# A change to a kernel

A Trainium2 kernel in raw Bass. Each change is traced through the code before it is run; then its result is given, and at the end why.

## The inputs

From the reference program:

~~~python
kernel_name = 'mk_macaron_d1_jaxref_r8_71fec9'
~~~

The reference program's inputs, by name, type and shape:

~~~text
L0_attn_x: float32 [4, 1024, 128]
L0_attn_norm1_scale: float32 [128]
L0_attn_norm2_scale: float32 [128]
L0_attn_Wq: float32 [128, 128]
L0_attn_bq: float32 [128]
L0_attn_Wk: float32 [128, 128]
L0_attn_bk: float32 [128]
L0_attn_Wv: float32 [128, 128]
L0_attn_bv: float32 [128]
L0_attn_Wg: float32 [128, 128]
L0_attn_bg: float32 [128]
L0_attn_Wo: float32 [128, 128]
L0_attn_bo: float32 [128]
L0_attn_router_W: float32 [128, 8]
L0_attn_router_b: float32 [8]
L0_attn_W1: float32 [8, 128, 512]
L0_attn_b1: float32 [8, 512]
L0_attn_W2: float32 [8, 512, 128]
L0_attn_b2: float32 [8, 128]
L0_ffn_router_w: float32 [16, 128]
L0_ffn_gate_up_w: float32 [16, 128, 256]
L0_ffn_down_w: float32 [16, 128, 128]
L0_ffn_shared_gate_w: float32 [256, 128]
L0_ffn_shared_up_w: float32 [256, 128]
L0_ffn_shared_down_w: float32 [128, 256]
~~~

## The kernel

This version passes the check below. Parts that the changes do not touch are left out, as marked.

~~~python
from contextlib import ExitStack
import numpy as np
import concourse.bass as bass
from concourse import mybir
P = 128
D = 128
BATCH = 4
SEQ_TILES = 8
TILES = BATCH * SEQ_TILES
TOKENS = TILES * P
LN_EPS = 1e-5
RSQRT_GUESS = float(0x5F3759DF)
FFN_EXPERTS = 16
FFN_HID = 128
SHARED = 256
FFN_TILES = 2 * TOKENS // P + FFN_EXPERTS - 1
PAIRS = (FFN_TILES + 1) // 2
MOE_EXPERTS = 8
MOE_HID = 512
HID_CHUNKS = MOE_HID // P
CAPACITY = int(1.25 * (TOKENS / MOE_EXPERTS))
CAP_TILES = CAPACITY // P
MOE_TILES = MOE_EXPERTS * CAP_TILES
MOE_ROWS = MOE_TILES * P
assert CAP_TILES * P == CAPACITY
HEADS = 16
DK = D // HEADS
CHUNK = 64
HOT, SIDE = 16, 2
# ... lines 30 to 35 stand in the diff
GROUPS = 2 * BATCH + 1
ROW = D + 2
BLOCKS = TILES + 1
BIAS_COLS = 5 * D
DEN_EPS = 1e-6
# ... lines 41 to 47 left out
CONST_WIDTHS = dict(
    ident=P, rev=FFN_EXPERTS, minus_half=2 * BATCH, with_eps=2 * BATCH,
    restart=FFN_EXPERTS * TILES, part=1, ones=FFN_EXPERTS,
    expert_base=MOE_EXPERTS, empty_row=MOE_TILES,
    lead=FFN_EXPERTS, expert_row=FFN_EXPERTS, restart9=FFN_EXPERTS * GROUPS, codes=2 * TILES, spare_row=2 * PAIRS, own_row=2 * PAIRS, headmask=D, headcol=HEADS, cos=SEQ_TILES * DK, sin=SEQ_TILES * DK,
# ... lines 53 to 62 left out
def token_numbers():
    b, j = np.divmod(np.arange(TILES), SEQ_TILES)
    return (SEQ_TILES * np.arange(P)[:, None] + j[None]) * BATCH + b[None]
def constants():
    p = np.arange(P)
    c = {}
    c["ident"] = np.eye(P)
# ... lines 70 to 74 left out
    c["part"] = p[:, None]
# ... lines 76 to 78 left out
    c["expert_row"] = np.tile(P * BLOCKS * np.arange(FFN_EXPERTS), (P, 1))
    c["restart9"] = np.tile((np.arange(FFN_EXPERTS * GROUPS) % GROUPS) != 0, (P, 1))
# ... lines 81 to 85 left out
    angle = (np.arange(SEQ_TILES * P, dtype=np.float32)[:, None] * inv[None]).astype(np.float32)
    cos = np.cos(angle).reshape(SEQ_TILES, P, half).transpose(1, 0, 2)
    sin = np.sin(angle).reshape(SEQ_TILES, P, half).transpose(1, 0, 2)
# ... lines 89 to 119 left out
    def sem(self, name):
        Scope.sems.append(self.nc.alloc_semaphore(f"{self.tag}_{name}"))
        return Scope.sems[-1]
# ... lines 123 to 129 left out
def load_first(sp, core, w, x):
# ... lines 131 to 141 left out
    for j in range(2, SEQ_TILES):
# ... lines 143 to 190 left out
        link(nc.vector.tensor_reduce(tops[k], values, axis=AX, op=ALU.max))
        link(nc.vector.tensor_tensor(same, values, by_row(tops[k]), ALU.is_equal))
        link(nc.vector.tensor_tensor(same, same, rank, ALU.mult))
        link(nc.vector.tensor_reduce(first, same, axis=AX, op=ALU.max))
# ... lines 195 to 198 left out
    def __init__(self, s, rows, back_slot, gates, depth=2):
        self.rows, self.back_slot, self.gates, self.depth = rows, back_slot, gates, depth
# ... lines 201 to 225 left out
    def __init__(self, s, rows, gates, depth, given=()):
# ... lines 227 to 250 left out
class ExpertRows:
    def __init__(self, s, ring):
        self.ring = ring
        self.rows = [s.sb(f"rows{k}", [P, 2, ROW]) for k in range(ring)]
        self.arrived = [s.sem(f"arrived{k}") for k in range(ring)]
    def width(self, pair):
        return min(2, FFN_TILES - 2 * pair)
    def load(self, sp, core, i, sides=(0, 1)):
        for h in sides[0:self.width(i)]:
            n = sp.value_load(core.tile_block[0:1, 2 * i + h:2 * i + h + 1], min_val=0, max_val=FFN_EXPERTS * BLOCKS - 1)
            sp.dma_start(self.rows[i % self.ring][:, h, :], core.expert_rows[bass.ds(n * P, P), :]).then_inc(self.arrived[i % self.ring], 16)
DOWN_PARTS = (range(0, 1), range(1, 2), range(2, BATCH))
def shared_down_of(nc, core, hid, down_ps, batches=range(BATCH)):
# ... lines 264 to 268 left out
class SharedUnits:
    def __init__(self, s, gate, up, banks=None):
        self.gate, self.up = gate, up
        self.gate_ps, self.up_ps = banks or [[s.ps(f"{name}_ps{k}") for k in range(2)] for name in ("gate", "up")]
        self.gate_done, self.up_done, self.kept = s.sem("unit_gate_done"), s.sem("unit_up_done"), s.sem("unit_kept")
    def product(self, nc, pe, core, n, first):
        j, h = divmod(n, 2)
        if n - first >= 2:
            pe.wait_ge(self.kept, n - first - 1)
# ... lines 278 to 281 left out
    def keep(self, nc, act, n, first):
# ... lines 283 to 285 left out
        nc.scalar.activation(self.up[:, n, :], self.up_ps[n % 2][:], ACT.Copy).then_inc(self.kept, 1)
def idle_products(nc, core, bank, count):
    for _ in range(count):
        nc.tensor.matmul(bank[:, 0:P * SIDE], core.ones16[:], core.const16[:, P:P + P * SIDE], start=True, stop=True, skip_group_check=True)
# ... lines 290 to 292 left out
def ffn_front(nc, core, tag, combine=None, load=None, shared=None):
    S = SEQ_TILES
# ... lines 295 to 297 left out
    with Scope(nc, tag) as s, nc.Block(no_gpsimd_drain=True) as block:
# ... lines 299 to 307 left out
        t_ps = [s.ps(f"t{k}") for k in range(2)]
        logits_ps = [s.ps(f"logits_ps{k}") for k in range(2)]
        units = SharedUnits(s, *shared) if shared else None
        stats_ready, scale_ready, pool_step, vec_step = (s.sem(n) for n in ("stats_ready", "scale_ready", "pool_step", "vec_step"))
        norm_ready, turned, turn_copied, logits_done, logits_read = (
            s.sem(n) for n in ("norm_ready", "turned", "turn_copied", "logits_done", "logits_read"))
# ... lines 314 to 319 left out
        rows = core.norm_rows.rearrange("(p j b) d -> j p b d", p=P, j=S)
        @block.sync
        def _(sp):
# ... lines 323 to 327 left out
            for j in range(S):
# ... lines 329 to 331 left out
                sp.dma_start(rows[j], norm[j % ring][:]).then_inc(stored[j % ring], 16)
# ... lines 333 to 353 left out
        def _(act):
# ... lines 355 to 363 left out
            def copy_turned(j):
                act.wait_ge(turned, j + 1)
                nc.scalar.activation(core.norm_t[:, j, :], t_ps[j % 2][:], ACT.Copy).then_inc(turn_copied, 1)
# ... lines 367 to 421 left out
        def _(pe):
            pe.wait_ge(core.const_loaded, 16)
            def turn(j):
                pe.wait_ge(norm_ready, j + 1)
                if j >= 2:
                    pe.wait_ge(turn_copied, j - 1)
                for b in range(BATCH):
                    last = nc.tensor.transpose(t_ps[j % 2][:, b * P:(b + 1) * P], norm[j % ring][:, b, :], core.c("ident"))
                last.then_inc(turned, 1)
            def route(j):
                pe.wait_ge(turn_copied, j + 1)
# ... lines 433 to 447 left out
def rank(nc, core, tag, pick, experts, tiles, capacity=None, load=None, shared=None):
# ... lines 449 to 451 left out
    with Scope(nc, tag) as s, nc.Block(no_gpsimd_drain=True) as block:
        both = s.sb("both", [P, experts, TILES], F16)
        upto = s.sb("upto", [P, experts, TILES])
# ... lines 455 to 474 left out
        whose = s.sb("whose", [P, 1])
# ... lines 476 to 481 left out
        units = SharedUnits(s, *shared) if shared else None
# ... lines 483 to 511 left out
        def _(vec):
            link = Linked(vec, vec_step)
            nc.vector.tensor_tensor(both[:], by_expert(pick[0]), by_expert(pick[1]), ALU.add).then_inc(both_ready, 1)
# ... lines 515 to 517 left out
            else:
                nc.vector.tensor_tensor(apart[:], core.tops[:, 1, :], core.tops[:, 0, :], ALU.subtract).then_inc(apart_ready, 1)
# ... lines 520 to 530 left out
            if capacity is None:
# ... lines 532 to 538 left out
                nc.vector.tensor_scalar(base[0:tiles, :], ends[0:tiles, :], core.c("part")[0:tiles, :], None,
                                        ALU.is_le, ALU.add, accum_out=whose[0:tiles, :]).then_inc(whose_ready, 1)
# ... lines 541 to 590 left out
        def _(pe):
# ... lines 592 to 597 left out
            nc.tensor.matmul(total_ps[:, 0:cells], core.ones16[:], flat(both[:]), start=True, stop=True).then_inc(counted, 1)
# ... lines 599 to 603 left out
                nc.tensor.matmul(whose_ps[0:1, 0:tiles], whose[0:tiles, :], core.c("ident")[0:tiles, 0:tiles],
                                 start=True, stop=True).then_inc(whose_turned, 1)
# ... lines 606 to 619 left out
def ffn_experts(nc, core, tag, shared=None, load=None):
    ring = 4
    width = lambda pair: min(2, FFN_TILES - 2 * pair)
    with Scope(nc, tag) as s, nc.Block(no_gpsimd_drain=True) as block:
        rows = [s.sb(f"rows{k}", [P, 2, D]) for k in range(ring)]
# ... lines 625 to 627 left out
        hid_t = [s.sb(f"hid_t{k}", [P, 2 * P]) for k in range(2)]
        out = [s.sb(f"out{k}", [P, 2, D]) for k in range(2)]
        t_ps, down_ps = s.ps("t_ps"), s.ps("down_ps")
        gu_ps = [s.ps(f"gu_ps{k}", [P, 2, 2 * FFN_HID]) for k in range(2)]
        ht_ps = [s.ps(f"ht_ps{k}") for k in range(2)]
# ... lines 633 to 635 left out
        turned, turn_copied, gu_done, silu_done, hid_ready = (
            s.sem(n) for n in ("turned", "turn_copied", "gu_done", "silu_done", "hid_ready"))
        hid_turned, hid_copied, out_done, out_copied = (
            s.sem(n) for n in ("hid_turned", "hid_copied", "out_done", "out_copied"))
        shared_ready, shared_done, x_updated = s.sem("shared_ready"), s.sem("shared_done"), s.sem("x_updated")
        units = SharedUnits(s, *shared, banks=(ht_ps, out_ps)) if shared else None
# ... lines 642 to 654 left out
        def _(pe):
# ... lines 656 to 659 left out
            for i in range(PAIRS + 3):
                if i < PAIRS:
# ... lines 662 to 664 left out
                    pe.wait_ge(arrived[i % ring], 32 * (i // ring) + 16 * width(i))
                    if i >= 1:
                        pe.wait_ge(turn_copied, i)
                    for h in range(width(i)):
                        last = nc.tensor.transpose(t_ps[:, h * P:(h + 1) * P], rows[i % ring][:, h, :], core.c("ident"))
                    last.then_inc(turned, 1)
                q = i - 1
                if 0 <= q < PAIRS:
                    pe.wait_ge(turn_copied, q + 1)
# ... lines 674 to 678 left out
                if 0 <= q < PAIRS:
                    pe.wait_ge(hid_ready, q + 1)
                    if shared and q == 0:
                        pe.wait_ge(units.kept, UNITS - RANK_UNITS)
                    for h in range(width(q)):
                        last = nc.tensor.transpose(ht_ps[q % 2][:, h * P:(h + 1) * P], hid[q % 2][:, h, :], core.c("ident"))
                    last.then_inc(hid_turned, 1)
                q = i - 3
                if 0 <= q < PAIRS:
                    pe.wait_ge(hid_copied, q + 1)
# ... lines 689 to 693 left out
                    last.then_inc(out_done, 1)
                j, part = divmod(i - 3, 4)
                if shared and i >= 3 and j < SEQ_TILES and part < len(DOWN_PARTS):
                    if part == 0:
                        pe.wait_ge(shared_ready, j + 1)
                        if j >= 1:
                            pe.wait_ge(x_updated, j)
# ... lines 701 to 704 left out
        def _(act):
            for n in range(RANK_UNITS, UNITS if shared else 0):
                units.keep(nc, act, n, RANK_UNITS)
            for i in range(PAIRS + 3):
                if i < PAIRS:
# ... lines 710 to 712 left out
                    nc.scalar.activation(rows_t[i % 2][:, 0:width(i) * P], t_ps[:, 0:width(i) * P], ACT.Copy).then_inc(turn_copied, 1)
                q = i - 1
                if 0 <= q < PAIRS:
# ... lines 716 to 718 left out
                    nc.scalar.activation(gate[q % 2][:, 0:width(q), :], gu_ps[q % 2][:, 0:width(q), 0:FFN_HID], ACT.Silu).then_inc(silu_done, 1)
                q = i - 3
                if 0 <= q < PAIRS:
                    act.wait_ge(out_done, q + 1)
# ... lines 723 to 727 left out
        def _(vec):
            for i in range(PAIRS + 2):
                q = i - 1
                if 0 <= q < PAIRS:
                    vec.wait_ge(silu_done, q + 1)
                    if q >= 2:
                        vec.wait_ge(hid_turned, q - 1)
                    nc.vector.tensor_tensor(hid[q % 2][:, 0:width(q), :], gate[q % 2][:, 0:width(q), :],
                                            gu_ps[q % 2][:, 0:width(q), FFN_HID:], ALU.mult).then_inc(hid_ready, 1)
                q = i - 2
                if 0 <= q < PAIRS:
                    vec.wait_ge(hid_turned, q + 1)
                    if q >= 2:
                        vec.wait_ge(out_done, q - 1)
                    nc.vector.tensor_copy(hid_t[q % 2][:, 0:width(q) * P], ht_ps[q % 2][:, 0:width(q) * P]).then_inc(hid_copied, 1)
                if shared and i % 4 == 1 and i // 4 < SEQ_TILES:
                    if i == 1:
                        vec.wait_ge(units.kept, UNITS - RANK_UNITS)
                    both = [part[:, i // 4 * 2:i // 4 * 2 + 2, :] for part in shared]
                    nc.vector.tensor_tensor(both[0], both[0], both[1], ALU.mult).then_inc(shared_ready, 1)
                if shared and i % 4 == 2 and 1 <= i // 4 <= SEQ_TILES:
# ... lines 749 to 751 left out
                    nc.vector.scalar_tensor_tensor(xj, down_ps[:].rearrange("p (b d) -> p b d", d=D), 0.5, xj, ALU.mult, ALU.add
                                                   ).then_inc(x_updated, 1)
        @block.sync
        def _(sp):
            for q in range(PAIRS):
                sp.wait_ge(out_copied, q + 1)
                sp.dma_start(stores[:, 2 * q:2 * q + width(q), :], out[q % 2][:, 0:width(q), :]).then_inc(stored[q % 2], 16)
                if load and q % 4 == 2 and q // 4 < SEQ_TILES:
                    sp.wait_ge(shared_ready, q // 4 + 1)
# ... lines 761 to 785 left out
def attention(nc, core, tag, combine):
    S = SEQ_TILES
# ... lines 788 to 795 left out
    with Scope(nc, tag) as s, nc.Block(no_gpsimd_drain=True) as block:
# ... lines 797 to 839 left out
        rows = core.moe_rows[:, 0:D].rearrange("(p j b) d -> j p b d", p=P, j=S)
# ... lines 841 to 844 left out
        def _(sp):
            for j in range(S):
                sp.wait_ge(sig["r2_ready"], j + 1)
                sp.dma_start(rows[j], r2[j % 2][:]).then_inc(r2_stored[j % 2], 16)
# ... lines 849 to 1071 left out
                    last = nc.tensor.transpose(ring.bank(what, j)[:, b * P:(b + 1) * P], src(b), core.c("ident"))
# ... lines 1073 to 1174 left out
def moe_experts(nc, core, tag, back):
# ... lines 1176 to 1180 left out
    with Scope(nc, tag) as s, nc.Block(no_gpsimd_drain=True) as block:
        rows = [s.sb(f"rows{k}", [P, CAP_TILES, ROW2]) for k in range(2)]
# ... lines 1183 to 1189 left out
        t_ps = [s.ps(f"t_ps{k}") for k in range(2)]
        hid_ps = [s.ps(f"hid_ps{k}") for k in range(4)]
        out_ps = [s.ps(f"out_ps{k}") for k in range(2)]
        arrived = [[s.sem(f"arrived{k}_{part}") for part in range(2)] for k in range(2)]
        stored = [s.sem(f"stored{k}") for k in range(2)]
        turned, turn_copied, hid_done, gelu_done, out_done, out_kept, returned, out_copied = (
            s.sem(n) for n in ("turned", "turn_copied", "hid_done", "gelu_done", "out_done", "out_kept", "returned", "out_copied"))
        gate_step, gate_ready = s.sem("gate_step"), s.sem("gate_ready")
        units = [(c, h) for h in range(2) for c in range(HID_CHUNKS)]
# ... lines 1199 to 1205 left out
        def _(pool):
# ... lines 1207 to 1225 left out
            for k in range(2):
                pool.wait_ge(core.r2_stored[k], 16 * (SEQ_TILES // 2))
# ... lines 1228 to 1236 left out
        def _(pe):
            def turn(e):
                for k, (lo, hi) in enumerate(parts):
                    pe.wait_ge(arrived[e % 2][k], 16 * (hi - lo) * (e // 2 + 1))
                    if e >= 1:
                        pe.wait_ge(turn_copied, 2 * (e - 1) + k + 1)
                    if e >= 2:
                        pe.wait_ge(out_copied, 2 * (e - 2) + k + 1)
                    for t in range(lo, hi):
                        last = nc.tensor.transpose(t_ps[k][:, (t - lo) * P:(t - lo + 1) * P], rows[e % 2][:, t, 0:D], core.c("ident"))
                    last.then_inc(turned, 1)
            def turn_back(e):
                for k, (lo, hi) in enumerate(back_parts):
                    pe.wait_ge(out_kept, 2 * e + k + 1)
                    if e + 1 < MOE_EXPERTS:
                        pe.wait_ge(turn_copied, 2 * (e + 1) + k + 1)
                    for t in range(lo, hi):
                        last = nc.tensor.transpose(t_ps[k][:, (t - lo) * D:(t - lo + 1) * D], out_t[:, t * P:(t + 1) * P], core.c("ident"))
                    last.then_inc(returned, 1)
            def second(e, h):
                pe.wait_ge(gelu_done, len(units) * e + HID_CHUNKS * (h + 1))
# ... lines 1258 to 1262 left out
                last.then_inc(out_done, 1)
            idle_products(nc, core, hid_ps[0], 46)
            pe.wait_ge(core.moe_loaded, 16 * (2 + MOE_EXPERTS))
            turn(0)
            for e in range(MOE_EXPERTS):
                for u, (c, h) in enumerate(units):
                    n = len(units) * e + u
                    pe.wait_ge(turn_copied, 2 * e + h + 1)
# ... lines 1271 to 1283 left out
        def _(act):
            act.wait_ge(core.moe_loaded, 16 * (2 + MOE_EXPERTS))
            for e in range(MOE_EXPERTS):
                for u, (c, h) in enumerate(units):
                    n = len(units) * e + u
                    act.wait_ge(hid_done, n + 1)
                    if u == 0 and e >= 2:
                        act.wait_ge(out_done, 2 * (e - 1))
# ... lines 1292 to 1295 left out
        def _(vec):
            def copy_turned(e):
                for k, (lo, hi) in enumerate(parts):
                    vec.wait_ge(turned, 2 * e + k + 1)
                    if e >= 2 and k == 0:
                        vec.wait_ge(hid_done, len(units) * (e - 1))
                    nc.vector.tensor_scalar(rows_t[e % 2][:, lo * P:hi * P], t_ps[k][:, 0:(hi - lo) * P], core.norm2[:], None, ALU.mult
                                            ).then_inc(turn_copied, 1)
            def keep(e, h):
                vec.wait_ge(out_done, 2 * e + h + 1)
# ... lines 1306 to 1309 left out
            def gates(e):
                here = slice(e * CAP_TILES, (e + 1) * CAP_TILES)
# ... lines 1312 to 1315 left out
                nc.vector.tensor_tensor(share[:, 0, :], rows[e % 2][:, :, D], first[:, here], ALU.mult)
                link(nc.vector.tensor_tensor(share[:, 1, :], rows[e % 2][:, :, D + 1], core.second[:, here], ALU.mult))
                nc.vector.tensor_tensor(gate[e % 2][:], share[:, 0, :], share[:, 1, :], ALU.add).then_inc(gate_ready, 1)
            def copy_out(e):
                vec.wait_ge(gate_ready, e + 1)
                for k, (lo, hi) in enumerate(back_parts):
# ... lines 1322 to 1324 left out
                    nc.vector.tensor_tensor(out[e % 2][:, lo:hi, :], t_ps[k][:, 0:(hi - lo) * D].rearrange("p (t d) -> p t d", d=D),
# ... lines 1326 to 1328 left out
            copy_turned(0)
            gates(0)
            for e in range(MOE_EXPERTS):
# ... lines 1332 to 1335 left out
                if e + 1 < MOE_EXPERTS:
                    copy_turned(e + 1)
# ... lines 1338 to 1342 left out
def front_scatter(nc, core, tag, back, shared, expert_rows):
    S = SEQ_TILES
    ring = 4
    tiles = 2 * PAIRS
    with Scope(nc, tag) as s, nc.Block(no_gpsimd_drain=True) as block:
# ... lines 1348 to 1357 left out
        picks = [s.sb(f"picks{k}", [P, FFN_EXPERTS, GROUPS], F16) for k in range(2)]
        upto = [s.sb(f"upto{k}", [P, FFN_EXPERTS, GROUPS], F16) for k in range(2)]
# ... lines 1360 to 1362 left out
        count, used, ends, begin, ahead, left, inside, at = (
            s.sb(n, [P, FFN_EXPERTS]) for n in ("count", "used", "ends", "begin", "ahead", "left", "inside", "at"))
        rounded = s.sb("rounded", [P, FFN_EXPERTS], I32)
        whose, block_of, filled = (s.sb(n, [P, 1]) for n in ("whose", "block_of", "filled"))
        filled_wide = s.sb("filled_wide", [P, P])
        t_ps = [s.ps(f"t{k}") for k in range(2)]
        logits_ps, place_ps = s.ps("logits_ps"), s.ps("place_ps")
        units = SharedUnits(s, *shared)
        stats_ready, root_ready, scale_ready, vec_step = (s.sem(n) for n in ("stats_ready", "root_ready", "scale_ready", "vec_step"))
        norm_ready, copied, turned, turn_copied, logits_done, logits_read = (
# ... lines 1373 to 1379 stand in the diff
        scattered = [s.sem(f"scattered{k}") for k in range(ring)]
        tables_ready = s.sem("tables_ready")
        def blank_rows(eng, begin, end):
            eng.wait_ge(ends_ready, 1)
            for e in range(begin, end):
                n = eng.value_load(row_end[0:1, e:e + 1], min_val=0, max_val=(FFN_EXPERTS * BLOCKS - 1) * P)
                eng.dma_start(core.expert_rows[bass.ds(n, P), :], blank[:]).then_inc(blanked, 16)
# ... lines 1387 to 1394 left out
        def _(sp):
# ... lines 1396 to 1398 left out
            blank_rows(sp, 0, SYNC_BLANKS)
# ... lines 1400 to 1423 left out
        def _(act):
# ... lines 1425 to 1436 left out
            def copy_turned(j):
                act.wait_ge(turned, j + 1)
                nc.scalar.activation(core.norm_t[:, j, :], t_ps[j % 2][:], ACT.Copy).then_inc(turn_copied, 1)
# ... lines 1440 to 1445 left out
                                     ACT.Copy).then_inc(logits_read, 1)
            def gate_of(j):
                act.wait_ge(picked, j + 1)
                nc.scalar.activation(norm[j % ring][:, :, :, D + 1], core.tops[:].rearrange("p k (b j) -> p k b j", b=BATCH)[:, :, :, j],
# ... lines 1450 to 1455 stand in the diff
                    units.keep(nc, act, lo, 0)
                if 1 <= i <= S:
                    gate_of(i - 1)
                if i < S:
                    copy_turned(i)
                    second_copy(i)
# ... lines 1462 to 1468 stand in the diff
            link = Linked(vec, vec_step)
            link(nc.vector.memset(blank[:], 0.0))
            def measure(j):
                xj = core.x[:, :, j, :]
# ... lines 1473 to 1482 left out
            def roots(j):
                two = slice(j, j + 2)
# ... lines 1485 to 1497 left out
            def choose(j):
                mine = picks[j % 2]
                lead = core.c("lead") if j == 0 else upto[(j - 1) % 2][:, :, GROUPS - 1]
# ... lines 1501 to 1507 left out
                nc.vector.tensor_tensor_scan(flat(upto[j % 2][:]), core.c("restart9"), flat(mine[:]), 0.0, ALU.mult, ALU.add
                                             ).then_inc(picked, 1)
            def slots(j):
# ... lines 1511 to 1516 left out
                place = place_ps[:, 0:FFN_EXPERTS * 2 * BATCH].rearrange("p (e g) -> p e g", e=FFN_EXPERTS)
                nc.vector.tensor_tensor(chosen[:], by_group(place), by_group(picks[j % 2][:, :, 1:]), ALU.mult).then_inc(place_read, 1)
                vec.wait_ge(place_read, j + 1)
                link(nc.vector.tensor_reduce(slot[:], chosen[:], axis=AX, op=ALU.add))
                nc.vector.tensor_copy(slot_int[:, j, :], slot[:]).then_inc(slots_ready, 1)
# ... lines 1522 to 1530 stand in the diff
                link(nc.vector.tensor_tensor_scan(ends[rows, :], core.c("ones")[rows, :], used[rows, :], 0.0, ALU.mult, ALU.add))
                link(nc.vector.tensor_tensor(begin[rows, :], ends[rows, :], used[rows, :], ALU.subtract))
                link(nc.vector.tensor_scalar(ahead[rows, :], begin[rows, :], core.c("part")[rows, :], -float(P), ALU.subtract, ALU.mult))
                link(nc.vector.tensor_tensor(left[rows, :], count[rows, :], ahead[rows, :], ALU.subtract))
                link(nc.vector.scalar_tensor_tensor(inside[rows, :], ahead[rows, :], 0.0, left[rows, :], ALU.is_ge, ALU.mult))
                nc.vector.tensor_reduce(filled[rows, :], inside[rows, :], axis=AX, op=ALU.max)
                link(nc.vector.tensor_tensor(at[rows, :], ahead[rows, :], core.c("expert_row")[rows, :], ALU.add))
                link(nc.vector.scalar_tensor_tensor(at[rows, :], inside[rows, :], 0.0, at[rows, :], ALU.is_gt, ALU.mult))
                link(nc.vector.tensor_reduce(block_of[rows, :], at[rows, :], axis=AX, op=ALU.add))
                nc.vector.tensor_copy(filled_wide[rows, :], filled[rows, :].to_broadcast([tiles, P]))
                nc.vector.tensor_scalar(begin[rows, :], ends[rows, :], core.c("part")[rows, :], None,
                                        ALU.is_le, ALU.add, accum_out=whose[rows, :]).then_inc(table_ready, 1)
                vec.wait_ge(table_turned, 1)
                nc.vector.tensor_scalar(core.tile_block[:], t_ps[0][0:1, tiles:2 * tiles], 1.0 / P, None, ALU.mult).then_inc(tables_ready, 1)
                nc.vector.tensor_scalar(core.expert_ids[:], t_ps[0][0:1, 0:tiles], float(FFN_EXPERTS - 1), None, ALU.min)
                link(nc.vector.tensor_scalar(core.valid[:], t_ps[1][:, 0:tiles], core.c("part"), None, ALU.is_gt))
# ... lines 1547 to 1550 left out
            for j in range(S):
                choose(j)
                slots(j)
                if j + 3 < S:
                    measure(j + 3)
# ... lines 1556 to 1561 stand in the diff
                pe.wait_ge(norm_ready, j + 1)
                if j >= 2:
                    pe.wait_ge(turn_copied, j - 1)
                for b in range(BATCH):
                    last = nc.tensor.transpose(t_ps[j % 2][:, b * P:(b + 1) * P], norm[j % ring][:, 0, b, 0:D], core.c("ident"))
                last.then_inc(turned, 1)
            def route(j):
                pe.wait_ge(turn_copied, j + 1)
# ... lines 1570 to 1574 left out
                        core.ffn_router[:], start=True, stop=True)
                last.then_inc(logits_done, 1)
            def place(j):
                if j < 2:
                    idle_products(nc, core, units.gate_ps[j], (24, 28)[j])
# ... lines 1580 to 1590 stand in the diff
                lo, hi = units_at(i)
                if hi > lo:
                    units.product(nc, pe, core, lo, 0)
                if i < S:
# ... lines 1595 to 1611 stand in the diff
    with Scope(nc, tag) as s, nc.Block(no_gpsimd_drain=True) as block:
        rows_t = [s.sb(f"rows_t{k}", [P, 2 * P]) for k in range(2)]
        gate = [s.sb(f"gate{k}", [P, 2, FFN_HID]) for k in range(2)]
        hid = [s.sb(f"hid{k}", [P, 2, FFN_HID]) for k in range(2)]
        hid_t = [s.sb(f"hid_t{k}", [P, 2 * P]) for k in range(2)]
# ... lines 1617 to 1620 left out
        t_ps, down_ps = s.ps("t_ps"), s.ps("down_ps")
        gu_ps = [s.ps(f"gu_ps{k}", [P, 2, 2 * FFN_HID]) for k in range(2)]
        ht_ps = [s.ps(f"ht_ps{k}") for k in range(2)]
        out_ps = [s.ps(f"out_ps{k}") for k in range(2)]
        stored = [s.sem(f"stored{k}") for k in range(deep)]
        turned, turn_copied, gu_done, silu_done, hid_ready = (
            s.sem(n) for n in ("turned", "turn_copied", "gu_done", "silu_done", "hid_ready"))
        hid_turned, hid_copied, out_done, out_copied, code_read, target_ready = (
            s.sem(n) for n in ("hid_turned", "hid_copied", "out_done", "out_copied", "code_read", "target_ready"))
        shared_ready, shared_done, x_updated = s.sem("shared_ready"), s.sem("shared_done"), s.sem("x_updated")
        landed = lambda i: 32 * (i // ring) + 16 * width(i)
        @block.sync
        def _(sp):
# ... lines 1634 to 1638 left out
            for k in range(deep):
                sp.wait_ge(stored[k], 16 * sum(width(q) for q in range(k, PAIRS, deep)))
            back.load(sp, 0)
        @block.gpsimd
        def _(pool):
            for q in range(PAIRS):
                pool.wait_ge(target_ready, q + 1)
                pool.wait_ge(out_copied, q + 1)
                for h in range(width(q)):
                    n = 2 * q + h
                    pool.indirect_dma_start(
                        out=core.ffn_pairs, out_offset=bass.IndirectOffsetOnAxis(ap=target[:, n:n + 1], axis=0),
                        in_=out[q % deep][:, h, :], in_offset=None,
                    ).then_inc(stored[q % deep], 16)
# ... lines 1653 to 1659 stand in the diff
                        expert[2 * i + h] = pe.value_load(
                            core.expert_ids[0:1, 2 * i + h:2 * i + h + 1], min_val=0, max_val=FFN_EXPERTS - 1)
                    pe.wait_ge(arrived[i % ring], landed(i))
                    if i >= 1:
                        pe.wait_ge(turn_copied, i)
                    for h in range(width(i)):
                        last = nc.tensor.transpose(t_ps[:, h * P:(h + 1) * P], rows[i % ring][:, h, 0:D], core.c("ident"))
                    last.then_inc(turned, 1)
                q = i - 1
                if 0 <= q < PAIRS:
                    pe.wait_ge(turn_copied, q + 1)
                    for h in range(width(q)):
                        last = nc.tensor.matmul(gu_ps[q % 2][:, h, :], rows_t[q % 2][:, h * P:(h + 1) * P],
                                                core.gate_up[:, expert[2 * q + h], :], start=True, stop=True)
                    last.then_inc(gu_done, 1)
                q = i - 2
                if 0 <= q < PAIRS:
                    pe.wait_ge(hid_ready, q + 1)
# ... lines 1678 to 1685 stand in the diff
                    for h in range(width(q)):
                        last = nc.tensor.matmul(out_ps[q % 2][:, h * P:(h + 1) * P], hid_t[q % 2][:, h * P:(h + 1) * P],
                                                core.down[:, expert.pop(2 * q + h), :], start=True, stop=True)
# ... lines 1689 to 1698 stand in the diff
        @block.scalar
        def _(act):
            for i in range(PAIRS + 3):
                if i < PAIRS:
# ... lines 1703 to 1705 left out
                    nc.scalar.activation(rows_t[i % 2][:, 0:width(i) * P], t_ps[:, 0:width(i) * P], ACT.Copy).then_inc(turn_copied, 1)
                q = i - 1
                if 0 <= q < PAIRS:
                    act.wait_ge(gu_done, q + 1)
# ... lines 1710 to 1717 stand in the diff
                    act.wait_ge(code_read, q + 1)
                    for h in range(width(q)):
                        last = nc.scalar.activation(out[q % deep][:, h, :], out_ps[q % 2][:, h * P:(h + 1) * P], ACT.Copy,
                                                    scale=gate_of[:, 2 * q + h:2 * q + h + 1])
# ... lines 1722 to 1728 stand in the diff
                    if q >= 2:
                        vec.wait_ge(hid_turned, q - 1)
                    nc.vector.tensor_tensor(hid[q % 2][:, 0:width(q), :], gate[q % 2][:, 0:width(q), :],
                                            gu_ps[q % 2][:, 0:width(q), FFN_HID:], ALU.mult).then_inc(hid_ready, 1)
                    vec.wait_ge(arrived[q % ring], landed(q))
                    here = slice(2 * q, 2 * q + width(q))
                    nc.vector.tensor_scalar(gate_of[:, here], rows[q % ring][:, 0:width(q), D + 1], 0.25, 0.25, ALU.mult, ALU.add)
                    nc.vector.tensor_tensor(code[:, here], rows[q % ring][:, 0:width(q), D].bitcast(I32), core.valid[:, here], ALU.mult
# ... lines 1737 to 1749 stand in the diff
                    j = i // 4 - 1
                    vec.wait_ge(shared_done, j + 1)
                    xj = core.x[:, :, j, :]
                    nc.vector.scalar_tensor_tensor(xj, down_ps[:].rearrange("p (b d) -> p b d", d=D), 0.5, xj, ALU.mult, ALU.add
                                                   ).then_inc(x_updated, 1)
def last_sum(nc, core, back, out):
    out_steps = out.rearrange("b (j p) d -> j p b d", p=P)
    with nc.Block(no_gpsimd_drain=True) as block:
        out_stored = core.out_stored
        @block.sync
        def _(sp):
            sp.wait_ge(back.arrived[0], 16)
            for j in range(1, SEQ_TILES):
                back.load(sp, j)
            for j in range(SEQ_TILES):
                sp.wait_ge(back.used, j + 1)
                sp.dma_start(out_steps[j], core.x[:, :, j, :]).then_inc(out_stored, 16)
            sp.wait_ge(out_stored, 16 * SEQ_TILES)
        @block.vector
        def _(vec):
            for j in range(SEQ_TILES):
                back.add(nc, vec, core.x[:, :, j, :], j)
def allocate(nc, stack):
    core = Core()
    def sb(name, shape, dt=F32):
        return stack.enter_context(nc.sbuf_tensor(f"core_{name}", shape, dt))
    core.x = sb("x", [P, BATCH, SEQ_TILES, D])
    core.a1 = sb("a1", [P, BATCH, SEQ_TILES, D])
    core.norm_t = core.a1[:].rearrange("p b j d -> p (b j d)").rearrange("p (j n) -> p j n", j=SEQ_TILES)
    core.const = sb("const", [P, CONST_COLS])
    core.gate_up = sb("gate_up", [P, FFN_EXPERTS, 2 * FFN_HID])
    core.down = sb("down", [P, FFN_EXPERTS, D])
    core.ffn_router = sb("ffn_router", [P, FFN_EXPERTS])
    core.shared_gate = sb("shared_gate", [P, SHARED])
    core.shared_up = sb("shared_up", [P, SHARED])
    core.shared_down = sb("shared_down", [P, 2, D])
    core.qkvg = sb("qkvg", [P, 4, D])
    core.wo = sb("wo", [P, D])
    core.norm1 = sb("norm1", [P, 1])
    core.norm2 = sb("norm2", [P, 1])
    core.moe_router = sb("moe_router", [P, MOE_EXPERTS])
    core.router_bias = sb("router_bias", [P, MOE_EXPERTS])
    core.b1 = sb("b1", [P, MOE_EXPERTS * HID_CHUNKS])
    core.b2 = sb("b2", [P, MOE_EXPERTS])
    core.moe_w = sb("moe_w", [P, 2, MOE_EXPERTS * MOE_HID])
    core.w1 = core.moe_w[:, 0, :].rearrange("p (e n) -> p e n", e=MOE_EXPERTS)
    core.w2 = core.moe_w[:, 1, :].rearrange("p (e k c) -> p e k c", e=MOE_EXPERTS, k=HID_CHUNKS)
    core.shared_ups = core.moe_w[:].rearrange("p k n -> p (k n)").rearrange("p (u n) -> p u n", u=UNITS)
    core.bias_row = sb("bias_row", [1, BIAS_COLS])
    core.bias3 = sb("bias3", [3, BIAS_COLS], BF16)
    core.const16 = sb("const16", [P, P + P * SIDE + TILES], F16)
    core.zero = sb("zero", [P, ZERO_ROWS * D])
    core.ones16 = sb("ones16", [P, P], F16)
    core.r2 = [sb(f"r2_{k}", [P, BATCH, D]) for k in range(2)]
    core.ones_bf = sb("ones_bf", [3, P], BF16)
    core.pick_all = stack.enter_context(nc.sbuf_tensor("core_pick", [P, 2, TILES * FFN_EXPERTS], F32))
    core.tops = sb("tops", [P, 2, TILES])
    core.logits = sb("logits", [P, TILES, MOE_EXPERTS])
    core.gates = sb("gates", [P, 2, TILES])
    core.moe_gates = sb("moe_gates", [P, SEQ_TILES, BATCH, 2])
    core.second = sb("second", [P, MOE_TILES])
    core.back_slot = sb("back_slot", [P, 2, TILES], I32)
    core.gather_id = sb("gather_id", [P, 2 * PAIRS], I32)
    core.scatter_id = sb("scatter_id", [P, MOE_TILES], I32)
    core.expert_ids = sb("expert_ids", [1, 2 * PAIRS], I32)
    core.tile_block = sb("tile_block", [1, 2 * PAIRS], I32)
    core.valid, core.spare = sb("valid", [P, 2 * PAIRS]), sb("spare", [P, 2 * PAIRS])
    core.pick = [core.pick_all[:, k, :].rearrange("p (t e) -> p t e", e=FFN_EXPERTS) for k in range(2)]
    core.moe_pick = [core.pick_all[:, k, 0:TILES * MOE_EXPERTS].rearrange("p (t e) -> p t e", e=MOE_EXPERTS) for k in range(2)]
    core.c = lambda name: core.const[:, CONST_AT[name][0]:CONST_AT[name][1]]
    core.norm_rows = nc.dram_tensor("norm_rows", [TOKENS, D], F32, kind="Internal").ap()
    core.ffn_out_rows = nc.dram_tensor("ffn_out_rows", [FFN_TILES * P, D], F32, kind="Internal").ap()
    core.moe_rows = nc.dram_tensor("moe_rows", [TOKENS, ROW2], F32, kind="Internal").ap()
    core.expert_rows = nc.dram_tensor("expert_rows", [FFN_EXPERTS * BLOCKS * P, ROW], F32, kind="Internal").ap()
    core.ffn_pairs = nc.dram_tensor("ffn_pairs", [2 * TOKENS + 2 * PAIRS * P, D], F32, kind="Internal").ap()
    core.moe_pairs = nc.dram_tensor("moe_pairs", [2 * TOKENS + MOE_ROWS, D], F32, kind="Internal").ap()
    return core
def add_semaphores(nc, core, stack):
    sem = lambda name: stack.enter_context(nc.semaphore(f"core_{name}"))
    core.x_loaded = [sem(f"x_loaded{j}") for j in range(SEQ_TILES)]
    core.const_loaded, core.shared_loaded, core.rank_loaded = sem("const_loaded"), sem("shared_loaded"), sem("rank_loaded")
    core.experts_loaded, core.bias_loaded = sem("experts_loaded"), sem("bias_loaded")
    core.attention_loaded, core.moe_loaded = sem("attention_loaded"), sem("moe_loaded")
    core.out_stored, core.blanked, core.gates_stored = sem("out_stored"), sem("blanked"), sem("gates_stored")
    core.r2_stored = [sem(f"r2_stored{k}") for k in range(2)]
def build(nc, w, x, out):
    Scope.sems = []
    with ExitStack() as stack:
        core = allocate(nc, stack)
# ... lines 1839 to 1841 left out
        with Scope(nc, "phase1") as first:
            shared = (first.sb("shared_gates", [P, UNITS, BATCH * P]), core.shared_ups)
            ffn_front(nc, core, "front1", load=lambda sp: load_first(sp, core, w, x), shared=shared)
            rank(nc, core, "rank1", core.pick, FFN_EXPERTS, 2 * PAIRS, load=lambda sp: load_rest(sp, core, w), shared=shared)
            ffn_experts(nc, core, "ffn1", shared=shared, load=lambda sp, j: load_moe(sp, core, w, j))
# ... lines 1847 to 1849 left out
        with Scope(nc, "mixture") as mixture:
            moe_back = PairRows(mixture, core.moe_pairs, None, depth=4)
            moe_experts(nc, core, "moe", moe_back)
            with Scope(nc, "phase3") as third:
                shared = (third.sb("shared_gates", [P, UNITS, BATCH * P]), core.shared_ups)
                expert_rows = ExpertRows(third, 5)
                front_scatter(nc, core, "front3", moe_back, shared, expert_rows)
                last_back = PairRows(third, core.ffn_pairs, None, depth=SEQ_TILES, given=moe_back.got)
                ffn_scatter(nc, core, "ffn3", shared, expert_rows, last_back)
# ... lines 1859 to 1890 left out
~~~

## The check

Each version is built for the chip and then run in the instruction-level simulator with its race detector on. The run must end, and the outputs must be finite and agree with the reference within bounds. A version can fail by a data race, a semaphore race, a deadlock, NaN or inf, wrong values, a read of memory that it has not written, or a refusal by the build. The simulator fills memory that was never written with NaN and refuses most reads of bytes that still belong to an earlier tile.

## Change 1, to the kernel above

~~~diff
--- before.py
+++ after.py
@@ -30,6 +30,7 @@
 ZERO_ROWS = 4
 ROWS_EARLY = 2
 ROW2 = D + 2
+TOTALS = slice(2 * BATCH * FFN_EXPERTS, 2 * BATCH * FFN_EXPERTS + FFN_EXPERTS)
 SYNC_BLANKS = 11
 FRONT_UNITS, RANK_UNITS, UNITS = 2, 11, 2 * SEQ_TILES
 ATTENTION_AHEAD = (3, 5, 5, 7, 8, 8, 8, 8)
@@ -1373,7 +1374,7 @@
             s.sem(n) for n in ("norm_ready", "copied", "turned", "turn_copied", "logits_done", "logits_read"))
         picked, placed, place_read, slots_ready, tanh_done = (
             s.sem(n) for n in ("picked", "placed", "place_read", "slots_ready", "tanh_done"))
-        totals_done, table_ready, table_turned = (s.sem(n) for n in ("totals_done", "table_ready", "table_turned"))
+        table_ready, table_turned = (s.sem(n) for n in ("table_ready", "table_turned"))
         row_end = s.sb("row_end", [1, FFN_EXPERTS], I32)
         blank = s.sb("blank", [P, ROW])
         ends_ready, blanked = s.sem("ends_ready"), s.sem("blanked")
@@ -1450,6 +1451,8 @@
                                      ACT.Tanh, scale=0.5).then_inc(tanh_done, 1)
             for i in range(S + 3):
                 lo, hi = units_at(i - 1)
+                if i > S:
+                    blank_rows(act, *((SYNC_BLANKS, SYNC_BLANKS + 3) if i == S + 1 else (SYNC_BLANKS + 3, FFN_EXPERTS)))
                 if i < S:
                     normalise(i)
                 if hi > lo:
@@ -1462,7 +1465,6 @@
                     copy_logits(i)
                 for n in range(lo + 1, hi):
                     units.keep(nc, act, n, 0)
-            blank_rows(act, SYNC_BLANKS, FFN_EXPERTS)
             rows_early(act, 1)
         @block.vector
         def _(vec):
@@ -1522,9 +1524,8 @@
                 vec.wait_ge(slots_ready, j + 1)
             def table():
                 rows = slice(0, tiles)
-                vec.wait_ge(totals_done, 1)
-                nc.vector.tensor_copy(row_end[:], place_ps[0:1, 0:FFN_EXPERTS]).then_inc(ends_ready, 1)
-                link(nc.vector.tensor_tensor(count[rows, :], place_ps[rows, 0:FFN_EXPERTS], core.c("expert_row")[rows, :], ALU.subtract))
+                nc.vector.tensor_copy(row_end[:], place_ps[0:1, TOTALS]).then_inc(ends_ready, 1)
+                link(nc.vector.tensor_tensor(count[rows, :], place_ps[rows, TOTALS], core.c("expert_row")[rows, :], ALU.subtract))
                 link(nc.vector.tensor_scalar(rounded[rows, :], count[rows, :], float(P - 1), None, ALU.add))
                 link(nc.vector.tensor_single_scalar(rounded[rows, :], rounded[rows, :], 7, ALU.arith_shift_right))
                 link(nc.vector.tensor_copy(used[rows, :], rounded[rows, :]))
@@ -1556,6 +1557,9 @@
                     if j % 2 == 0:
                         roots(j + 2)
             table()
+            vec.wait_ge(units.kept, 2)
+            both = [part[:, 0:2, :] for part in shared]
+            nc.vector.tensor_tensor(both[0], both[0], both[1], ALU.mult)
         @block.tensor
         def _(pe):
             def turn(j):
@@ -1580,11 +1584,23 @@
                 pe.wait_ge(picked, j + 1)
                 if j >= 1:
                     pe.wait_ge(place_read, j)
+                if j == S - 1:
+                    nc.tensor.matmul(place_ps[0:tiles, TOTALS], core.ones16[:, 0:tiles], upto[j % 2][:, :, GROUPS - 1],
+                                     start=True, stop=True, skip_group_check=True)
                 out = place_ps[:, 0:FFN_EXPERTS * 2 * BATCH].rearrange("p (e g) -> p e g", e=FFN_EXPERTS)
                 nc.tensor.matmul(out, core.ones16[:], upto[j % 2][:, :, 1:], start=True, stop=False)
                 nc.tensor.matmul(out, core.const16[:, 0:P], picks[j % 2][:, :, 1:], start=False, stop=True).then_inc(placed, 1)
-            idle_products(nc, core, units.gate_ps[0], 70)
+            def turn_tables():
+                pe.wait_ge(table_ready, 1)
+                pe.wait_ge(turn_copied, S)
+                ident = core.c("ident")[0:tiles, 0:tiles]
+                nc.tensor.matmul(t_ps[0][0:1, 0:tiles], whose[0:tiles, :], ident, start=True, stop=True)
+                nc.tensor.matmul(t_ps[0][0:1, tiles:2 * tiles], block_of[0:tiles, :], ident, start=True, stop=True)
+                nc.tensor.matmul(t_ps[1][:, 0:tiles], filled_wide[0:tiles, :], ident, start=True, stop=True).then_inc(table_turned, 1)
+            idle_products(nc, core, units.gate_ps[0], 62)
             for i in range(S + 2):
+                if i == S + 1:
+                    turn_tables()
                 if i < S:
                     turn(i)
                     route(i)
@@ -1595,17 +1611,7 @@
                     place(i)
                 for n in range(lo + 1, hi):
                     units.product(nc, pe, core, n, 0)
-                if i == S - 1:
-                    pe.wait_ge(place_read, S)
-                    nc.tensor.matmul(place_ps[0:tiles, 0:FFN_EXPERTS], core.ones16[:, 0:tiles], upto[(S - 1) % 2][:, :, GROUPS - 1],
-                                     start=True, stop=True).then_inc(totals_done, 1)
-            pe.wait_ge(table_ready, 1)
-            pe.wait_ge(turn_copied, S)
-            ident = core.c("ident")[0:tiles, 0:tiles]
-            nc.tensor.matmul(t_ps[0][0:1, 0:tiles], whose[0:tiles, :], ident, start=True, stop=True)
-            nc.tensor.matmul(t_ps[0][0:1, tiles:2 * tiles], block_of[0:tiles, :], ident, start=True, stop=True)
-            nc.tensor.matmul(t_ps[1][:, 0:tiles], filled_wide[0:tiles, :], ident, start=True, stop=True).then_inc(table_turned, 1)
-            idle_products(nc, core, place_ps, 60)
+            idle_products(nc, core, place_ps, 40)
 def ffn_scatter(nc, core, tag, shared, expert_rows, back):
     ring, deep = expert_rows.ring, 4
     width, rows, arrived = expert_rows.width, expert_rows.rows, expert_rows.arrived
@@ -1653,7 +1659,7 @@
         @block.tensor
         def _(pe):
             expert = {}
-            idle_products(nc, core, down_ps, 26)
+            idle_products(nc, core, down_ps, 12)
             for i in range(PAIRS + 3):
                 if i < PAIRS:
                     for h in range(width(i)):
@@ -1678,8 +1684,8 @@
                     for h in range(width(q)):
                         last = nc.tensor.transpose(ht_ps[q % 2][:, h * P:(h + 1) * P], hid[q % 2][:, h, :], core.c("ident"))
                     last.then_inc(hid_turned, 1)
-                q = i - 3
-                if 0 <= q < PAIRS:
+                q = 0 if i == 2 else i - 3
+                if 0 <= q < PAIRS and i != 3:
                     pe.wait_ge(hid_copied, q + 1)
                     if q >= 2:
                         pe.wait_ge(out_copied, q - 1)
@@ -1689,10 +1695,9 @@
                     last.then_inc(out_done, 1)
                 j, part = divmod(i - 3, 4)
                 if i >= 3 and j < SEQ_TILES and part < len(DOWN_PARTS):
-                    if part == 0:
-                        pe.wait_ge(shared_ready, j + 1)
-                        if j >= 1:
-                            pe.wait_ge(x_updated, j)
+                    if part == 0 and j >= 1:
+                        pe.wait_ge(shared_ready, j)
+                        pe.wait_ge(x_updated, j)
                     last = shared_down_of(nc, core, shared[0][:, 2 * j:2 * j + 2, :], down_ps, DOWN_PARTS[part])
                     if part == len(DOWN_PARTS) - 1:
                         last.then_inc(shared_done, 1)
@@ -1710,8 +1715,8 @@
                     if q >= 2:
                         act.wait_ge(hid_ready, q - 1)
                     nc.scalar.activation(gate[q % 2][:, 0:width(q), :], gu_ps[q % 2][:, 0:width(q), 0:FFN_HID], ACT.Silu).then_inc(silu_done, 1)
-                q = i - 3
-                if 0 <= q < PAIRS:
+                q = 0 if i == 2 else i - 3
+                if 0 <= q < PAIRS and i != 3:
                     act.wait_ge(out_done, q + 1)
                     if q >= deep:
                         act.wait_ge(stored[q % deep], 32 * (q // deep))
@@ -1722,7 +1727,14 @@
                     last.then_inc(out_copied, 1)
         @block.vector
         def _(vec):
+            def copy_turned(q):
+                vec.wait_ge(hid_turned, q + 1)
+                if q >= 2:
+                    vec.wait_ge(out_done, q - 1)
+                nc.vector.tensor_copy(hid_t[q % 2][:, 0:width(q) * P], ht_ps[q % 2][:, 0:width(q) * P]).then_inc(hid_copied, 1)
             for i in range(PAIRS + 2):
+                if i == 2:
+                    copy_turned(0)
                 q = i - 1
                 if 0 <= q < PAIRS:
                     vec.wait_ge(silu_done, q + 1)
@@ -1737,13 +1749,9 @@
                                             ).then_inc(code_read, 1)
                     vec.wait_ge(code_read, q + 1)
                     nc.vector.tensor_tensor(target[:, here], code[:, here], core.spare[:, here], ALU.add).then_inc(target_ready, 1)
-                q = i - 2
-                if 0 <= q < PAIRS:
-                    vec.wait_ge(hid_turned, q + 1)
-                    if q >= 2:
-                        vec.wait_ge(out_done, q - 1)
-                    nc.vector.tensor_copy(hid_t[q % 2][:, 0:width(q) * P], ht_ps[q % 2][:, 0:width(q) * P]).then_inc(hid_copied, 1)
-                if i % 4 == 1 and i // 4 < SEQ_TILES:
+                if 1 <= i - 2 < PAIRS:
+                    copy_turned(i - 2)
+                if i % 4 == 1 and 1 <= i // 4 < SEQ_TILES:
                     both = [part[:, i // 4 * 2:i // 4 * 2 + 2, :] for part in shared]
                     nc.vector.tensor_tensor(both[0], both[0], both[1], ALU.mult).then_inc(shared_ready, 1)
                 if i % 4 == 2 and 1 <= i // 4 <= SEQ_TILES:
~~~

### Trace

1. The diff in order.
 - `TOTALS` = slice(128, 144), columns of `place_ps`.
 - Semaphore `totals_done` goes.
 - ACT in `front_scatter`: the one `blank_rows(11, 16)` becomes (11, 14) at i = 9 and (14, 16) at i = 10.
 - `table()` drops its wait and reads `TOTALS`.
 - Vector, after `table()`: waits `units.kept` ≥ 2 and multiplies units 0:2 of `shared` in place.
 - PE `place(7)`: a totals matmul ahead of the two placing matmuls.
 - `turn_tables()` runs at i = S+1 inside the loop; idle counts go 70→62, 60→40 and 26→12.
 - `ffn_scatter`: pair 0's output moves from i = 3 to i = 2 on PE and ACT, and its `hid_t` copy on Vector to the head of i = 2.
 - The `shared_ready` multiply starts at j = 1; PE waits `shared_ready` ≥ j.

2. Totals in PSUM. `out` covers columns 0:128 (16 experts by 8 groups) and `TOTALS` covers 128:144, so the bytes are disjoint inside one 512-column bank. Do the groups spoil each other? The totals matmul is `start=True, stop=True` and comes first; next `out` opens with `start=True`, then adds with `start=False`. The Trainium skill's PSUM page says a first-matmul flag clears the written bits of the bank in the touched quadrants, not the data. Nothing accumulates onto 128:144 afterwards, so its values stay. The pair on `out` has no other start between its two members. With the totals placed between them the sum would have broken; it is placed before both.

3. Operands of the totals. PAIRS = 40 because FFN_TILES = 64 + 15 = 79, so `tiles` = 80. The output is 80 partitions by 16 columns, lhsT `ones16[:, 0:80]`, rhs `upto[1][:, :, 8]`. The old matmul used `upto[(S - 1) % 2]`, the same buffer. PE waits `picked` ≥ 8 first, so `upto[1]` for j = 7 is written, and no `choose(8)` rewrites it.

4. Does Vector read the bank while PE writes it? PE waits `place_read` ≥ 7 before the totals matmul, which closes the read of j = 6. Matmuls complete in order, so the `placed` increment of the later matmul covers the totals. The wait on `placed` inside `slots(7)` is among left-out lines; the printed read of `place` for j = 7 already depends on it, and `table()` follows on the same queue. The next PE write to `place_ps` is `idle_products(place_ps, 40)`, columns 0:256, which would overwrite `TOTALS`. It comes after `turn_tables()`, which waits `table_ready` ≥ 1. That increment is on the last table instruction, behind the `row_end` copy and the linked `count` subtraction. Closed.

5. `turn_tables()` at i = 9. It writes `t_ps[0]` and `t_ps[1]` after `turn_copied` ≥ 8, so ACT has finished with both banks. `whose`, `block_of` and `filled_wide` precede `table_ready`. No `turn` follows, since i < 8 is false. The products that now come later in i = 9 use only the gate and up banks, while Vector reads `t_ps`.

6. Can the front block deadlock?
 - Vector reaches `table_ready` from picks, places and reads only; its final wait inside `table()` is `table_turned`.
 - PE at i = 8 runs `units_at(8)` products. A product n waits kept ≥ n − 1. For n = lo that is lo − 1, and for lo + 1 it is lo; units below lo belong to `units_at(7)` and earlier, kept by ACT at i = 8 or before, ahead of its new block on `ends_ready`.
 - ACT at i = 9 waits `ends_ready`, set at the start of `table()`, which needs nothing from ACT beyond i = 8. It then keeps the units produced at PE i = 8.
 - PE at i = 9 waits `table_ready`, then makes its products; ACT i = 10 keeps them.
 No cycle appears.

7. Blanks. 3 + 2 = 5 blanks equals the old 5, so `blanked` totals agree. Each call waits `ends_ready`, behind the linked memset of `blank` and the write of `row_end`. The rows blanked are the same, and the start condition has not weakened. `rows_early(act, 1)` still follows all of them.

8. The early multiply. Vector waits `kept` ≥ 2; in this block units start at 0 and `kept` increments on the second of each unit's ACT writes, so units 0 and 1 are both stored. Later ACT writes hit units 2 and up. Both inputs lie in SBUF at partition 0. The reader is PE in the next block, at i = 3, j = 0; what orders it with a multiply that has no increment? The end of the `nc.Block`, the same boundary that hands `core.valid` and unlinked products of the front to `ffn_scatter`. Only the Pool drain is switched off there by name.

9. Pair 0 in `ffn_scatter`, by hand.
 - PE i = 2: turn pair 2 (waits `turn_copied` ≥ 2), gate/up pair 1, transpose `hid[0]` after `hid_ready` ≥ 1, `hid_turned` = 1, then waits `hid_copied` ≥ 1.
 - Vector i = 1 gave `hid_ready` 1 and `code_read` 1. At i = 2 it first runs `copy_turned(0)`: needs `hid_turned` 1, gives `hid_copied` 1. Only then does it wait `silu_done` ≥ 2.
 - ACT i = 2: copies turn 2, Silu of pair 1 after `gu_done` 2, then `out_done` ≥ 1 and `code_read` ≥ 1. All are available.
 PE i = 3 skips; i = 4 gives q = 1, and the last, i = 42, gives q = 39. Vector's `1 <= i - 2` starts at i = 3, q = 1, and ends at i = 41, q = 39. Each pair occurs once.

10. Reuse after the shift. `ht_ps[0]` is rewritten at PE i = 4, after `hid_copied` ≥ 1 was met at i = 2; `ht_ps[1]` at i = 5, after `hid_copied` ≥ 2 at i = 4. `hid_t[0]` for q = 2 waits `out_done` ≥ 1. `out_ps[0]` for q = 2 waits `out_copied` ≥ 1. `expert.pop(0)` occurs at i = 2, after its gate/up use at i = 1.

11. Shared counts. Vector increments at i = 5, 9, …, 29, values 1 to 7. PE for j = 1 at i = 7 waits 1; for j = 7 at i = 31 waits 7. For j = 0, parts run at i = 3, 4, 5, and `shared_done` = 1 meets Vector's wait at i = 6. The multiply for j = 1 at Vector i = 5 precedes that wait, so no loop forms. `down_ps` for j ≥ 1 keeps `x_updated` ≥ j. SBUF allocation is unchanged.

12. Weighing: no fault is met. The riskiest new access is `TOTALS` sharing the placing bank; it is closed by its position before the `start=True` of `out` and by `pe.wait_ge(table_ready, 1)` before the idle products. The residue is the left-out `placed` wait and the block boundary. The forecast is that the version passes.

Verdict before the run: it passes the check (chance of passing: 88 in 100).

### Result

The version passed the check. It also gave the right result on a Trainium2 chip.

## Why change 1 passed

A near version failed with a data race:

~~~text
PsumBankConflict: PSUM bank conflict (core 0): DVE READ(front3_place_ps) and the earlier PE WRITE(front3_place_ps) both use PSUM bank 3, partitions 0-31, and nothing orders them: the earlier instruction is PE instruction #1571 and engine DVE is only synchronized with PE instructions through #1570.
Prior Instruction I-8878 :  PE Matmult out=[dt.float32@front3_place_ps_set+128:[[512, 80], [1, 16]]] in=[dt.float16@front3_upto1_set+8:[[144, 128], [9, 16]], dt.float16@core_ones16_set:[[128, 128], [1, 80]]] start_tensor_calc=True stop_tensor_calc=True tile_size=(128, 128) tile_position=(0, 0)  update:S[front3_totals_done]++1
[cut]
~~~

From that version to this one:

~~~diff
--- before.py
+++ after.py
@@ -1375,5 +1375,5 @@
         picked, placed, place_read, slots_ready, tanh_done = (
             s.sem(n) for n in ("picked", "placed", "place_read", "slots_ready", "tanh_done"))
-        totals_done, table_ready, table_turned = (s.sem(n) for n in ("totals_done", "table_ready", "table_turned"))
+        table_ready, table_turned = (s.sem(n) for n in ("table_ready", "table_turned"))
         row_end = s.sb("row_end", [1, FFN_EXPERTS], I32)
         blank = s.sb("blank", [P, ROW])
@@ -1525,5 +1525,4 @@
             def table():
                 rows = slice(0, tiles)
-                vec.wait_ge(totals_done, 1)
                 nc.vector.tensor_copy(row_end[:], place_ps[0:1, TOTALS]).then_inc(ends_ready, 1)
                 link(nc.vector.tensor_tensor(count[rows, :], place_ps[rows, TOTALS], core.c("expert_row")[rows, :], ALU.subtract))
@@ -1586,4 +1585,7 @@
                 if j >= 1:
                     pe.wait_ge(place_read, j)
+                if j == S - 1:
+                    nc.tensor.matmul(place_ps[0:tiles, TOTALS], core.ones16[:, 0:tiles], upto[j % 2][:, :, GROUPS - 1],
+                                     start=True, stop=True, skip_group_check=True)
                 out = place_ps[:, 0:FFN_EXPERTS * 2 * BATCH].rearrange("p (e g) -> p e g", e=FFN_EXPERTS)
                 nc.tensor.matmul(out, core.ones16[:], upto[j % 2][:, :, 1:], start=True, stop=False)
@@ -1608,7 +1610,4 @@
                 if i < S:
                     place(i)
-                if i == S - 1:
-                    nc.tensor.matmul(place_ps[0:tiles, TOTALS], core.ones16[:, 0:tiles], upto[(S - 1) % 2][:, :, GROUPS - 1],
-                                     start=True, stop=True, skip_group_check=True).then_inc(totals_done, 1)
                 for n in range(lo + 1, hi):
                     units.product(nc, pe, core, n, 0)
~~~

The easiest thing to break was the new totals matmul. It writes `place_ps[0:tiles, TOTALS]`, columns 128 to 143 of the bank whose columns 0 to 127 Vector reads in `slots(7)`. Disjoint columns do not help: the PSUM skill page states the collision rule by bank and quadrant, and the message names "PSUM bank 3, partitions 0-31".

The near version issued the totals after `place(7)`, with its own `totals_done`. Vector waited for that only in `table()`. The message says DVE was synchronized through PE #1570, while the totals were #1571. The DVE reader is not named; likely it is the `tensor_tensor` on `by_group(place)`.

Here the totals stand before both placing matmuls. The last of those carries `.then_inc(placed, 1)`, and matmuls complete in program order (TensorE skill page), so Vector's `placed` wait, in left-out lines, also covers the totals. `pe.wait_ge(place_read, j)` with j = 7 keeps them behind the read of j = 6. The first version used `pe.wait_ge(place_read, S)` instead.

Standing first also spares the two-matmul sum: `start=True` clears written bits, not data, so the totals survive the opening of `out`. `pe.wait_ge(table_ready, 1)` then holds back the idle products that would overwrite them.

The trace in hindsight. The forecast was right, and step 4 decided it: the `placed` increment covers the earlier totals matmul, and `place_read` ≥ 7 closes the previous read. Step 2 explained why the totals must not fall between the two placing matmuls.

Step 6 has a false only: "from picks, places and reads only". The printed loop also runs `measure(j + 3)` and `roots(j + 2)` before `table()`; the absence of a deadlock still stands. Step 4 calls the one with `table_ready` "the last table instruction", but `table()` goes on after it with `tile_block`, `expert_ids` and `valid`; it does stand behind both reads of `TOTALS`, so the conclusion holds.

Step 4 rested on the left-out `placed` wait; the near message supports it, since DVE was synchronized through #1570. Step 6 rested on the left-out `units_at`, and step 8 on block-boundary ordering. The simulator pass settles both doubts for the checker; the chip run gave right values.

To carry over. When a matmul is added to a PSUM bank that another engine is reading, check which increment covers it before that engine's next access to the bank and quadrant, even if its columns are disjoint. Check also that its `start=True` does not fall inside an open accumulation there.
